# A change to a kernel

A Trainium2 kernel in raw Bass. Each change is traced through the code before it is run; then its result is given, and at the end why.

## The inputs

From the reference program:

~~~python
kernel_name = 'mk_xattn_ffn_d1_seqx_r8_f024b9'
~~~

The reference program's inputs, by name, type and shape:

~~~text
x: float32 [8, 256, 256]
ctx_512: float32 [8, 64, 64]
L0_xattn_Wq: float32 [256, 256]
L0_xattn_Wkv_expand: float32 [512, 64]
L0_xattn_Wout: float32 [256, 256]
L0_ffn_w1: float32 [1024, 256]
L0_ffn_g1: float32 [256]
L0_ffn_w2: float32 [1024, 256]
L0_ffn_g2: float32 [256]
L0_ffn_w3: float32 [256, 1024]
L0_ffn_g3: float32 [1024]
~~~

## The kernel

This version passes the check below. Parts that the changes do not touch are left out, as marked.

~~~python
import concourse.bass as bass
from concourse import mybir
from contextlib import ExitStack
fp32 = mybir.dt.float32
bf16 = mybir.dt.bfloat16
i16 = mybir.dt.int16
ALU = mybir.AluOpType
ACT = mybir.ActivationFunctionType
AX = mybir.AxisListType
P = 128
ROUND = 1.5 * 2.0 ** 23
INT_BIAS = 0x4080
MASKED = -1.0e36
CLIP = 1e-4
def need(engine, semaphore, value):
    if isinstance(value, int) and value <= 0:
        return
    engine.wait_ge(semaphore, value)
def build_program(nc, x_d, xT_d, ctxT_d, wqT_d, wkvT_d, woutT_d, w1T_d, g1_d, w2T_d, g2_d, w3T_d, g3_d, out_d):
    B, S, D = x_d.shape
    L, _, _, SK = ctxT_d.shape
    H = g3_d.shape[0]
    NH = 16
    HD = D // NH
    TB = S // P
    DC = D // P
    HC = H // P
    HPC = NH // DC
    PR = HPC // 2
    BD = TB * D
    NT = B * TB
    WN = H * D // P
    BLK = WN // P
    stack = ExitStack()
    with stack:
        def sb(name, shape, dt=fp32):
            return stack.enter_context(nc.sbuf_tensor(name, shape, dt))
        def bank(name, columns=512):
            return stack.enter_context(nc.psum_tensor(name, [P, columns], fp32))
        def sem(name):
            return stack.enter_context(nc.semaphore(name))
# ... lines 42 to 69 left out
        probs = sb("probs", [P, TB, NH * SK])
# ... lines 71 to 101 left out
        scores_done, max_ready, shifted, probs_ready, sums_ready, recip_ready = map(sem, (
            "scores_done", "max_ready", "shifted", "probs_ready", "sums_ready", "recip_ready"))
        recip_wide, half_of_set, half_ready = sem("recip_wide"), sem("half_of_set"), sem("half_ready")
        pT_done, pT_ready, pv_done, rT_done, rT_ready, attnT_ready = map(sem, (
            "pT_done", "pT_ready", "pv_done", "rT_done", "rT_ready", "attnT_ready"))
# ... lines 107 to 111 left out
        AHEAD = 6
        def from_(b, first):
            return not isinstance(b, int) or b >= first
        def late(b):
            return isinstance(b, int) and AHEAD <= b < B
        def live(b):
            return not isinstance(b, int) or b < B
# ... lines 119 to 160 left out
        up1_done, up2_done, gate_ready, hh_ready, sq_ready, c_ready, cm_ready = map(sem, (
            "up1_done", "up2_done", "gate_ready", "hh_ready", "sq_ready", "c_ready", "cm_ready"))
        bound_ready, w_down_ready, ms_ready, r_ready, mh_ready, rmh_ready, qsh_ready, dqh_ready = map(sem, (
            "bound_ready", "w_down_ready", "ms_ready", "r_ready", "mh_ready", "rmh_ready", "qsh_ready", "dqh_ready"))
        qh_ready, hT_done, hT_ready, down_done, y_ready = map(sem, (
            "qh_ready", "hT_done", "hT_ready", "down_done", "y_ready"))
        stored = (sem("stored_even"), sem("stored_odd"))
        last_c_ready = sem("last_c_ready")
        def low_half(ap):
            return ap.bitcast(bf16).rearrange("p (n two) -> p n two", two=2)[:, :, 0]
        def schedule(engine, slot):
            for T in range(1, 3 * TB):
                slot(T, T % TB, T // TB)
            with engine.Fori(3, B - 2) as j:
                for t in range(TB):
                    slot(TB * j + t, t, j)
            for T in range(NT - 2 * TB, NT + 3):
                slot(T, T % TB, T // TB)
        def live_tile(T):
            return not isinstance(T, int) or 0 <= T < NT
        def last_tile(T):
            return isinstance(T, int) and T == NT - 1
        def tile_cols(b, t, n=D):
            return bass.ds(b * BD + t * D, n)
        with nc.Block() as block:
            @block.sync
            def _(sp):
                def load_x(b0, n):
                    return sp.dma_start(
                        x_sb[:, b0 * BD:(b0 + n) * BD].rearrange("p (n d) -> p n d", d=D),
                        x_d[b0:b0 + n].rearrange("b (t p) d -> p (b t) d", p=P))
                def load_xT(b0, n):
                    return sp.dma_start(xT[:, b0:b0 + n, :, :], xT_d[:, b0:b0 + n, :, :])
# ... lines 194 to 196 left out
                def load_w(i, w):
                    sp.dma_start(w_in[:, i * WN:(i + 1) * WN], w).then_inc(w_ld[i], 16)
# ... lines 199 to 208 left out
                def store(T, t):
                    need(sp, y_ready, T + 1)
                    sp.dma_start(out_d.rearrange("b s d -> (b s) d")[bass.ds(T * P, P), :],
                                 y[:, t, :]).then_inc(stored[t], 16)
# ... lines 213 to 218 left out
            def _(pool):
# ... lines 220 to 241 left out
                                base=SK - 1, pattern=[[0, 1]], channel_multiplier=-1)
                g.affine_select(out=key_half[:, 1:2], in_=key_half[:, 1:2], compare_op=ALU.is_ge, fill=0.0,
                                base=-SK, pattern=[[0, 1]], channel_multiplier=1)
                pool.wait_ge(ones_set, 5)
                g.affine_select(out=head_of[:], in_=head_of[:], compare_op=ALU.is_ge, fill=0.0, base=HD - 1,
                                pattern=[[HD, HPC]], channel_multiplier=-1).then_inc(const_set, 1)
                def row_scales(wave, b, n):
                    cols = slice(b * TB, (b + n) * TB)
                    pool.wait_ge(stats_done, b + n)
                    g.tensor_tensor(out=ln_ve[:, cols], in0=ln_mv[:, cols, 1], in1=ln_eps[:, cols],
                                    op=ALU.add).then_inc(ve_done, 1)
                    pool.wait_ge(ve_done, wave)
                    g.tensor_tensor(out=ln_rstd[:, cols], in0=ln_ve[:, cols], in1=neg_half[:, cols],
                                    op=ALU.pow).then_inc(rstd_done, 1)
                def keys(b):
                    need(pool, scores_done, b)
                    g.tensor_tensor(
                        out=k_pair[:], in0=kT[:, :, bass.ds(b * SK, SK)].unsqueeze(2).to_broadcast([P, DC, 2, SK]),
                        in1=half_of[:].unsqueeze(1).unsqueeze(3).to_broadcast([P, DC, 2, SK]),
                        op=ALU.mult).then_inc(kp_ready, 1)
                def values(b):
                    need(pool, pv_done, b)
                    v = v_all[:].rearrange("p b d -> p (b d)")[:, bass.ds(b * D, D)]
                    g.tensor_tensor(
                        out=v_pair[:], in0=v.rearrange("p (n h d) -> p n h d", h=2, d=HD),
                        in1=key_half[:].unsqueeze(1).unsqueeze(3).to_broadcast([P, 2 * PR, 2, HD]),
                        op=ALU.mult).then_inc(vp_ready, 1)
                pool.wait_ge(const_set, 3)
                row_scales(1, 0, 1)
                pool.wait_ge(kT_set, 2)
                pool.wait_ge(half_of_set, 1)
                keys(0)
                row_scales(2, 1, 2)
                keys(1)
                pool.wait_ge(v_set, 1)
                values(0)
                ath_step = [0]
                def step(instruction):
                    ath_step[0] += 1
                    instruction.then_inc(ath_steps, 1)
                    pool.wait_ge(ath_steps, ath_step[0])
                sq, poly, log, diff = (w_tmp[:, n, :] for n in range(4))
                def arctanh_terms():
                    pool.wait_ge(ws_ready, 1)
                    step(g.tensor_scalar(w_ln[:, 0, :], w_s[:], 1.0, None, ALU.add))
                    g.tensor_scalar(w_ln[:, 1, :], w_s[:], -1.0, 1.0, ALU.mult, ALU.add).then_inc(ln_in, 1)
                    step(g.tensor_tensor(out=sq, in0=w_s[:], in1=w_s[:], op=ALU.mult))
                    step(g.tensor_scalar(poly, sq, 2.0 / 13, 2.0 / 11, ALU.mult, ALU.add))
                    for n in (9, 7, 5, 3, 1):
                        step(g.tensor_tensor(out=poly, in0=poly, in1=sq, op=ALU.mult))
                        step(g.tensor_scalar(poly, poly, 2.0 / n, None, ALU.add))
                    step(g.tensor_tensor(out=poly, in0=poly, in1=w_s[:], op=ALU.mult))
                def log_branch():
                    pool.wait_ge(ln_out, 1)
                    pool.wait_ge(small_ready, 1)
                    step(g.tensor_tensor(out=log, in0=w_ln[:, 0, :], in1=w_ln[:, 1, :], op=ALU.subtract))
                    step(g.tensor_tensor(out=diff, in0=poly, in1=log, op=ALU.subtract))
                    step(g.tensor_tensor(out=diff, in0=diff, in1=w_small[:], op=ALU.mult))
                    step(g.tensor_tensor(out=diff, in0=log, in1=diff, op=ALU.add))
                    g.tensor_scalar(w_ath[:], diff, 0.5 / 127, None, ALU.mult).then_inc(ath_ready, 1)
                    pool.wait_ge(ath_ready, 1)
                    g.tensor_scalar(w_down[:], w_ath[:, 2:3], CLIP / 127, None, ALU.mult).then_inc(w_down_ready, 1)
                def half_sums(b):
                    need(pool, sums_ready, b)
                    for t in range(TB):
                        need(pool, probs_ready, 2 * b + t + 1)
                        e = probs[:, t, :].rearrange("p (n h k) -> p n h k", h=2, k=SK // 2)
                        last = g.tensor_tensor(out=half_sum[:, t, :, :], in0=e[:, :, 0, :], in1=e[:, :, 1, :],
                                               op=ALU.add)
                    last.then_inc(half_ready, 1)
                def factor(b):
                    need(pool, b_stats, b + 1)
                    g.tensor_tensor(out=fb_ve[:], in0=fb_mv[:, :, 1], in1=one_eps[:], op=ALU.mult).then_inc(b_ve, 1)
                    need(pool, b_ve, 2 * b + 1)
                    g.tensor_tensor(out=fb_ve[:], in0=fb_ve[:], in1=eps_eps[:], op=ALU.add).then_inc(b_ve, 1)
                    need(pool, b_ve, 2 * b + 2)
                    g.tensor_tensor(out=fb_a[:, bass.ds(b * TB, TB)], in0=fb_ve[:], in1=neg_half[:, 0:TB],
                                    op=ALU.pow).then_inc(b_a, 1)
                    need(pool, b_a, b + 1)
                    g.tensor_tensor(out=fb_bound[:], in0=fb_a[:, bass.ds(b * TB, TB)], in1=over_clip[:],
                                    op=ALU.mult).then_inc(fbb_ready, 1)
                def token_scale(b):
                    need(pool, rmx_ready, b + 1)
                    need(pool, fbb_ready, b + 1)
                    need(pool, qx_ready, 2 * b)
                    for t in range(TB):
                        last = g.tensor_scalar(qs_x[:, t, :], rm_x[:, t, :], 127.0, fb_bound[:, t:t + 1], ALU.mult, ALU.min)
                    last.then_inc(qsx_ready, 1)
                def scaled(b):
                    need(pool, xc_ready, b + 1)
                    need(pool, qx_ready, 2 * b)
                    for t in range(TB):
                        last = g.tensor_tensor(out=u[:, t, :, :],
                                               in0=xc[:, t, :].unsqueeze(1).to_broadcast([P, 2, D]),
                                               in1=g12[:], op=ALU.mult)
                    last.then_inc(u_ready, 1)
                def iteration(j):
                    if from_(j, 3):
                        token_scale(j - 3)
                    if from_(j, 1):
                        values(j)
                    if from_(j, 2):
                        factor(j - 2)
                    if live(j + 2):
                        keys(j + 2)
                    if from_(j, 2):
                        scaled(j - 2)
                    if live(j + 1):
                        half_sums(j + 1)
                def gained(T, t):
                    need(pool, hh_ready, T + 1)
                    g.tensor_tensor(out=c_h[:, t, :], in0=hh[:, t, :], in1=g3b[:], op=ALU.mult).then_inc(c_ready, 1)
                def scales(T, t, b):
                    now, before = slice(t, t + 1), slice(1 - t, 2 - t)
                    if live_tile(T - 1):
                        need(pool, cm_ready, T)
                        need(pool, bound_ready, T)
                    if live_tile(T):
                        need(pool, sq_ready, T + 1)
                        g.tensor_tensor(out=ms_h[:, now], in0=sum_sq[:, now], in1=rms_eps[:],
                                        op=ALU.add).then_inc(ms_ready, 1)
                    if live_tile(T - 1):
                        g.tensor_scalar(m_h[:, before], c_max[:, before], bound_h[:, before], 127.0, ALU.mult,
                                        ALU.max).then_inc(mh_ready, 1)
                    if live_tile(T):
                        need(pool, ms_ready, T + 1)
                        g.tensor_tensor(out=r_h[:, now], in0=ms_h[:, now], in1=neg_half[:, 0:1],
                                        op=ALU.pow).then_inc(r_ready, 1)
                    if live_tile(T - 1):
                        need(pool, mh_ready, T)
                        need(pool, y_ready, T - 2)
                        g.tensor_tensor(out=dq_h[:, before], in0=m_h[:, before], in1=w_down[:],
                                        op=ALU.mult).then_inc(dqh_ready, 1)
                    if live_tile(T):
                        need(pool, r_ready, T + 1)
                        need(pool, boundx_ready, b + 1)
                        g.tensor_tensor(out=bound_h[:, now], in0=r_h[:, now], in1=bound_x[:, bass.ds(2 * T + 1, 1)],
                                        op=ALU.mult).then_inc(bound_ready, 1)
                def slot(T, t, b):
                    if live_tile(T) and not last_tile(T):
                        gained(T, t)
                    if t == 0 and late(b + AHEAD):
                        factor(b + AHEAD)
                        scaled(b + AHEAD)
                    scales(T, t, b)
                    if t == 1 and late(b + AHEAD):
                        token_scale(b + AHEAD)
                half_sums(0)
                row_scales(3, 3, 2)
                iteration(0)
                row_scales(4, 5, B - 5)
                pool.wait_ge(v_set, 4)
                pool.wait_ge(g_ld, 48)
                iteration(1)
                arctanh_terms()
                iteration(2)
                iteration(3)
                log_branch()
                for j in range(4, B - 1):
                    iteration(j)
                token_scale(4)
                values(7)
                factor(5)
                scaled(5)
                token_scale(5)
                slot(0, 0, 0)
                schedule(pool, slot)
            @block.tensor
            def _(pe):
                def transpose(out, in_, n=P):
                    return nc.tensor.matmul(out, in_, ident[0:n, 0:n], is_transpose=True, start=True, stop=True)
                pe.wait_ge(ident_set, 1)
                def values_of(b, bank_):
                    for n in range(2):
                        last = nc.tensor.matmul(bank_[:, n * D:(n + 1) * D], ctxT[:, b + n, :, :],
                                                wkvT[:, D:2 * D], start=True, stop=True)
                    last.then_inc(v_done, 1)
                def query(b):
                    need(pe, rT_ready, b - 2)
                    for oc in range(DC):
                        for kc in range(DC):
                            last = nc.tensor.matmul(bank5[:, oc * S:(oc + 1) * S], wqT[:, kc, oc * P:(oc + 1) * P],
                                                    xT[:].rearrange("p b c s -> p (b c s)")[:, bass.ds((b * DC + kc) * S, S)], start=(kc == 0), stop=(kc == DC - 1))
                    last.then_inc(q_done, 1)
                def scores(b):
                    need(pe, shifted, 2 * b)
                    for r in range(PR):
                        nc.tensor.matmul(wide[:, r * 512:r * 512 + 2 * P], ident_h[:], mask_h[:],
                                         start=True, stop=True)
                    need(pe, qT_ready, b + 1)
                    need(pe, kp_ready, b + 1)
                    for t in range(TB):
                        for c in range(DC):
                            for r in range(PR):
                                rows, at = slice(32 * r, 32 * r + 32), r * 512 + (t * DC + c) * P
                                last = nc.tensor.matmul(wide[:, at:at + P], qT[rows, c, t * P:(t + 1) * P],
                                                        k_pair[rows, c, :, :], start=(t == 1), stop=True,
                                                        skip_group_check=True)
                    last.then_inc(scores_done, 1)
                def probs_T(b, t):
                    need(pe, probs_ready, 2 * b + t + 1)
                    for g in range(2):
                        need(pe, pT_ready, 4 * b + 2 * t + g - 1)
                        for i in range(PR):
                            n = g * PR + i
                            last = transpose(halves[g][:, i * P:(i + 1) * P], probs[:, t, n * P:(n + 1) * P])
                        last.then_inc(pT_done, 1)
                def weigh(b):
                    need(pe, pT_ready, 4 * b + 4)
                    need(pe, vp_ready, b + 1)
                    need(pe, bank4_free, b)
                    for c in range(DC):
                        for r in range(PR):
                            last = nc.tensor.matmul(bank4[32 * r:32 * r + 32, c * S:(c + 1) * S],
                                                    v_pair[:, c * PR + r, :, :], probsT[:, c * PR + r, :],
                                                    start=True, stop=True)
                    last.then_inc(pv_done, 1)
                def recip_T(b):
                    need(pe, recip_wide, b + 1)
                    if live(b + 2):
                        need(pe, qT_ready, b + 3)
                    for c in range(DC):
                        for t in range(TB):
                            last = transpose(bank5[:, c * S + t * P:c * S + (t + 1) * P], recip_w[:, t, c * P:(c + 1) * P])
                    last.then_inc(rT_done, 1)
                def project(b):
                    need(pe, attnT_ready, b + 1)
                    for t in range(TB):
                        for c in range(DC):
                            last = nc.tensor.matmul(bank4[:, t * D:(t + 1) * D], attnT[:, c, t * P:(t + 1) * P],
                                                    woutT[:, c, :], start=(c == 0), stop=(c == DC - 1))
                    last.then_inc(wo_done, 1)
                def keep_warm(n):
                    for _ in range(n):
                        nc.tensor.matmul(wide[:, 1536:1536 + P], ones[:], ones[:], start=True, stop=True)
                pe.wait_ge(const_set, 1)
                keep_warm(8)
                pe.wait_ge(wq_ld, 16)
                for kc in range(DC):
                    last = nc.tensor.matmul(bank7[:, 0:D], ones[:], wqT[:, kc, :], start=(kc == 0), stop=(kc == DC - 1))
                last.then_inc(wq_summed, 1)
                pe.wait_ge(ctx_ld, 16)
                pe.wait_ge(wkv_ld, 16)
                for c in range(DC):
                    last = nc.tensor.matmul(wide[:, (2 + c) * 512:(3 + c) * 512], wkvT[:, c * P:(c + 1) * P],
                                            ctxT[:, :, 0, :], start=True, stop=True)
                last.then_inc(kT_done, 1)
                pe.wait_ge(xT0_in, 16)
                pe.wait_ge(wq_centred, 1)
                query(0)
                pe.wait_ge(kT_set, 2)
                pe.wait_ge(cast_set, 1)
                pe.wait_ge(const_set, 3)
                scores(0)
                pe.wait_ge(xT12_in, 16)
                query(1)
                values_of(0, bank4)
                values_of(2, bank7)
                pe.wait_ge(v_set, 1)
                values_of(4, bank4)
                def transposed(bank_, q, n):
                    return nc.tensor.matmul(bank_[:].bitcast(bf16)[:, n * P:(n + 1) * P], low_half(q), ident_h[:],
                                            is_transpose=True, start=True, stop=True)
                def tokens_T(b, bank_):
                    need(pe, xqT_ready, b)
                    for t in range(TB):
                        need(pe, qx_ready, 2 * b + t + 1)
                        for w in range(2):
                            for c in range(DC):
                                last = transposed(bank_, q_x[:, t, w, c * P:(c + 1) * P], (t * 2 + w) * DC + c)
                    last.then_inc(xT_done, 1)
                def weight_sum():
                    need(pe, rT_ready, 1)
                    pe.wait_ge(abs_done, 3)
                    nc.tensor.matmul(bank5[:, 0:3], ones[:], abs_sum[:], start=True, stop=True).then_inc(wsum_done, 1)
                def iteration(j):
                    if live(j + 1):
                        scores(j + 1)
                    if j == 0:
                        pe.wait_ge(v_set, 2)
                    probs_T(j, 0)
                    if j == 0:
                        values_of(6, bank5)
                    if from_(j, 3):
                        need(pe, rT_ready, j)
                        tokens_T(j - 3, bank5)
                    if from_(j, 1):
                        project(j - 1)
                    probs_T(j, 1)
                    if j == 0:
                        pe.wait_ge(v_set, 4)
                    if j == 1:
                        weight_sum()
                        pe.wait_ge(ws_ready, 1)
                    if from_(j, 3):
                        need(pe, xqT_ready, j - 2)
                    if live(j + 2):
                        query(j + 2)
                    weigh(j)
                    recip_T(j)
                iteration(0)
                pe.wait_ge(wout_ld, 16)
                pe.wait_ge(xT_in, 16)
                iteration(1)
                for j in range(2, B - 1):
                    iteration(j)
                pe.wait_ge(tern_ready, 3)
                def xqT_cols(T, n):
                    return xqT[:].rearrange("p t n k -> p (t n k)")[:, bass.ds((T * 2 * DC + n) * P, P)]
                def up(T, t, b, w):
                    if w == 0:
                        need(pe, xqT_ready, b + 1)
                        need(pe, gate_ready, T)
                    else:
                        need(pe, hh_ready, T)
                    w_cols = wT[:, w * WN:(w + 1) * WN].rearrange("p (c h) -> p c h", c=DC)
                    for n in range(H // 512):
                        for c in range(DC):
                            last = nc.tensor.matmul(wide[:, (w * 2 + n) * 512:(w * 2 + n + 1) * 512],
                                                    xqT_cols(T, w * DC + c), w_cols[:, c, n * 512:(n + 1) * 512],
                                                    start=(c == 0), stop=(c == DC - 1))
                    last.then_inc((up1_done, up2_done)[w], 1)
                def hidden_T(T, t):
                    need(pe, qh_ready, T + 1)
                    need(pe, hT_ready, T - 1)
                    for n in range(HC):
                        last = transposed(hT_banks[t], q_h[:, t, n * P:(n + 1) * P], n)
                    last.then_inc(hT_done, 1)
                def down(T, t):
                    need(pe, hT_ready, T + 1)
                    if isinstance(T, int) and T in (1, 3):
                        pe.wait_ge(xqT_ready, AHEAD + 1 + T // 2)
                    need(pe, y_ready, T - 1)
                    w_cols = wT[:, 2 * WN:3 * WN].rearrange("p (n d) -> p n d", d=D)
                    for n in range(HC):
                        last = nc.tensor.matmul(down_banks[t][:, 0:D], hT[:, t, n, :], w_cols[:, n, :],
                                                start=(n == 0), stop=(n == HC - 1))
                    last.then_inc(down_done, 1)
                def slot(T, t, b):
                    if live_tile(T + 1):
                        up(T + 1, 1 - t, b + t, 1)
                    if live_tile(T + 2):
                        up(T + 2, t, b + 1, 0)
                    if live_tile(T - 2):
                        down(T - 2, t)
                    if live_tile(T - 1):
                        hidden_T(T - 1, 1 - t)
                    if t == 0 and late(b + AHEAD - 1) and b > 0:
                        need(pe, y_ready, 2 * (b - 1))
                        tokens_T(b + AHEAD - 1, bank7)
# ... lines 592 to 609 left out
                def query_copy(b):
                    need(act, q_done, b + 1)
                    need(act, scores_done, b)
                    a.copy(qT[:].rearrange("p c s -> p (c s)"), bank5[:]).then_inc(qT_ready, 1)
                def probs_T_copy(b, t):
                    for g in range(2):
                        need(act, pT_done, 4 * b + 2 * t + g + 1)
                        a.copy(probsT[:, g * PR:(g + 1) * PR, t * P:(t + 1) * P],
                               halves[g][:].rearrange("p (n s) -> p n s", s=P)).then_inc(pT_ready, 1)
                def recip_widen(b):
                    need(act, recip_ready, b + 1)
                    a.copy(recip_w[:].rearrange("p t (n d) -> p (t n) d", d=HD),
                           recip[:].rearrange("p t n -> p (t n)").unsqueeze(2).to_broadcast(
                               [P, TB * NH, HD])).then_inc(recip_wide, 1)
                def recip_T_copy(b):
                    need(act, rT_done, b + 1)
                    a.copy(recipT[:].rearrange("p c s -> p (c s)"), bank5[:]).then_inc(rT_ready, 1)
                def exponentials(b, t):
                    need(act, shifted, 2 * b + t + 1)
                    a.activation(probs[:, t, :], probs[:, t, :], ACT.Exp,
                                 scale=ln_rstd[:, bass.ds(2 * b + t, 1)]).then_inc(probs_ready, 1)
                def abs_sums(i):
                    a.activation(wT[:, bass.ds(i * WN, WN)], w_in[:, bass.ds(i * WN, WN)], ACT.Abs,
                                 accum_out=abs_sum[:, bass.ds(i, 1)]).then_inc(abs_done, 1)
                def weight_sums(i):
                    act.wait_ge(w_ld[i], 16)
                    abs_sums(i)
                def weight_tanh(i):
                    a.activation(w_in[:, bass.ds(i * WN, WN)], w_in[:, bass.ds(i * WN, WN)], ACT.Tanh,
                                 scale=w_inv[:, bass.ds(i, 1)]).then_inc(tanh_ready, 1)
# ... lines 640 to 643 left out
                def values_copy(b, bank_):
                    act.wait_ge(v_done, b // 2 + 1)
                    a.copy(v_all[:, b:b + 2, :].rearrange("p b d -> p (b d)"), bank_[:]).then_inc(v_set, 1)
# ... lines 647 to 655 left out
                def quantise(b):
                    need(act, u_ready, b + 1)
                    need(act, qsx_ready, b + 1)
                    need(act, xT_done, b)
                    for t in range(TB):
                        for w in range(2):
                            last = a.activation(q_x[:, t, w, :], u[:, t, w, :], ACT.Identity,
                                                scale=qs_x[:, t, w:w + 1], bias=round_c[:, 0:1])
                        last.then_inc(qx_ready, 1)
                def tokens_T_copy(b, bank_):
                    need(act, xT_done, b + 1)
                    n = TB * 2 * DC * P
                    a.activation(xqT[:].rearrange("p t n k -> p (t n k)")[:, bass.ds(b * n, n)], bank_[:].bitcast(i16),
                                 ACT.Identity, bias=round_c[:, 1:2]).then_inc(xqT_ready, 1)
                def iteration(j):
                    if from_(j, 2):
                        recip_T_copy(j - 1)
                    if from_(j, 3):
                        quantise(j - 3)
                    recip_widen(j)
                    probs_T_copy(j, 0)
                    if from_(j, 3):
                        tokens_T_copy(j - 3, bank5)
                    if live(j + 1):
                        exponentials(j + 1, 0)
                    probs_T_copy(j, 1)
                    if live(j + 1):
                        exponentials(j + 1, 1)
                    if live(j + 2):
                        query_copy(j + 2)
# ... lines 686 to 695 left out
                recip_T_copy(0)
                weight_sums(2)
                iteration(1)
                act.wait_ge(inv_ready, 1)
                weight_tanh(0)
                act.wait_ge(rstd_done, 4)
                iteration(2)
                weight_tanh(1)
                act.wait_ge(ln_in, 1)
                a.activation(w_ln[:], w_ln[:], ACT.Ln).then_inc(ln_out, 1)
                iteration(3)
                weight_tanh(2)
                for j in range(4, 6):
                    iteration(j)
                def silu(T, t, b):
                    need(act, up1_done, T + 1)
                    need(act, dqx_ready, b + 1)
                    a.activation(gate[:, t, :], wide[:, 0:H], ACT.Silu,
                                 scale=dq_x[:, bass.ds(2 * T, 1)]).then_inc(gate_ready, 1)
                def square(T, t, b):
                    need(act, hh_ready, T + 1)
                    need(act, rootx_ready, b + 1)
                    a.activation(sq_junk[:, t, :], hh[:, t, :], ACT.Square, scale=root_x[:, bass.ds(2 * T + 1, 1)],
                                 accum_out=sum_sq[:, t:t + 1]).then_inc(sq_ready, 1)
                def hidden_T_copy(T, t):
                    need(act, hT_done, T + 1)
                    a.activation(hT[:, t, :, :].rearrange("p n k -> p (n k)"), hT_banks[t][:].bitcast(i16), ACT.Identity,
                                 bias=round_c[:, 1:2]).then_inc(hT_ready, 1)
                def slot(T, t, b):
                    if live_tile(T + 1):
                        silu(T + 1, 1 - t, b + t)
                    if live_tile(T):
                        square(T, t, b)
                    if t == 0 and late(b + AHEAD - 1) and b > 0:
                        quantise(b + AHEAD - 1)
                    if t == 1 and late(b + AHEAD - 1) and b > 0:
                        tokens_T_copy(b + AHEAD - 1, bank7)
                    if live_tile(T - 2):
                        hidden_T_copy(T - 2, t)
                recip_T_copy(5)
                quantise(3)
                recip_widen(6)
                probs_T_copy(6, 0)
                tokens_T_copy(3, bank5)
                probs_T_copy(6, 1)
                exponentials(7, 0)
                recip_T_copy(6)
                exponentials(7, 1)
                silu(0, 0, 0)
                probs_T_copy(7, 0)
                probs_T_copy(7, 1)
                quantise(4)
                recip_widen(7)
                silu(1, 1, 0)
                recip_T_copy(7)
                tokens_T_copy(4, bank7)
                square(0, 0, 0)
                quantise(5)
                tokens_T_copy(5, bank7)
                schedule(act, slot)
            @block.vector
            def _(dve):
                v = nc.vector
                def measure(b):
                    for t in range(TB):
                        v.bn_stats(ln_bn[:, TB * b + t, :], x_sb[:, tile_cols(b, t)]).then_inc(bn_done, 1)
                    need(dve, bn_done, 2 * b + 2)
                def aggregate(b):
                    for t in range(TB):
                        last = v.bn_aggr(ln_mv[:, TB * b + t, :], ln_bn[:, TB * b + t, :])
                    last.then_inc(stats_done, 1)
                def by_head(ap, t):
                    return ap[:].rearrange("p (r t n k) -> p r t n k", r=PR, t=TB, k=SK)[:, :, t, :, :]
                def by_pair(ap):
                    return ap.rearrange("p (r n) -> p r n", r=PR)
                def maximum(b, t):
                    need(dve, scores_done, b + 1)
                    v.tensor_reduce(out=by_pair(row_max[:, t, :]), in_=by_head(wide, t), op=ALU.max,
                                    axis=AX.X).then_inc(max_ready, 1)
                def shift(b, t):
                    need(dve, max_ready, 2 * b + t + 1)
                    need(dve, pT_done, 4 * b - 2 + 2 * t if not isinstance(b, int) or b else 0)
                    v.tensor_tensor(probs[:, t, :].rearrange("p (r n k) -> p r n k", r=PR, k=SK), by_head(wide, t),
                                    by_pair(row_max[:, t, :]).unsqueeze(3).to_broadcast([P, PR, 2 * DC, SK]),
                                    ALU.subtract).then_inc(shifted, 1)
                def sums(b):
                    need(dve, half_ready, b + 1)
                    v.tensor_reduce(out=row_sum[:], in_=half_sum[:], op=ALU.add, axis=AX.X).then_inc(sums_ready, 1)
                    need(dve, sums_ready, b + 1)
                    need(dve, recip_wide, b)
                    v.reciprocal(recip[:], row_sum[:]).then_inc(recip_ready, 1)
                def divide(b):
                    need(dve, pv_done, b + 1)
                    need(dve, rT_ready, b + 1)
                    v.tensor_tensor(attnT[:].rearrange("p c s -> p (c s)"), bank4[:],
                                    recipT[:].rearrange("p c s -> p (c s)"), ALU.mult).then_inc(attnT_ready, 1)
                def residual(b):
                    need(dve, wo_done, b + 1)
                    cols = bass.ds(b * BD, BD)
                    v.tensor_tensor(x_sb[:, cols], bank4[:], x_sb[:, cols], ALU.add).then_inc(bank4_free, 1)
                def ternary(i):
                    need(dve, tanh_ready, i + 1)
                    v.tensor_scalar(wT[:, i * WN:(i + 1) * WN], w_in[:, i * WN:(i + 1) * WN], ROUND, ROUND, ALU.add,
                                    ALU.subtract).then_inc(tern_ready, 1)
                dve.wait_ge(ident_set, 1)
                v.tensor_copy(ident_h[:], ident[:]).then_inc(cast_set, 1)
                dve.wait_ge(const_set, 3)
                v.tensor_reduce(out=half_of[:], in_=head_of[:].rearrange("p (r h) -> p h r", h=2), op=ALU.add,
                                axis=AX.X).then_inc(half_of_set, 1)
                dve.wait_ge(wq_summed, 1)
                v.scalar_tensor_tensor(out=wqT[:], in0=bank7[:, 0:D].unsqueeze(1).to_broadcast([P, DC, D]),
                                       scalar=-1.0 / D, in1=wqT[:], op0=ALU.mult, op1=ALU.add).then_inc(wq_centred, 1)
                dve.wait_ge(kT_done, 1)
                v.tensor_scalar(kT[:, 0, :], wide[:, 1024:1536], float(HD) ** -0.5, None, ALU.mult).then_inc(kT_set, 1)
                dve.wait_ge(x0_in, 16)
                measure(0)
                aggregate(0)
                dve.wait_ge(x12_in, 16)
                for b in (1, 2):
                    measure(b)
                    aggregate(b)
                maximum(0, 0)
                maximum(0, 1)
                shift(0, 0)
                shift(0, 1)
                def measure_sum(b):
                    for t in range(TB):
                        v.bn_stats(fb_bn[:, t, :], x_sb[:, tile_cols(b, t)]).then_inc(b_bn, 1)
                    need(dve, b_bn, 2 * b + 2)
                def aggregate_sum(b):
                    for t in range(TB):
                        last = v.bn_aggr(fb_mv[:, t, :], fb_bn[:, t, :])
                    last.then_inc(b_stats, 1)
                def centre(b):
                    need(dve, b_stats, b + 1)
                    for t in range(TB):
                        last = v.tensor_scalar(xc[:, t, :], x_sb[:, tile_cols(b, t)], fb_mv[:, t, 0:1], None,
                                               ALU.subtract)
                    last.then_inc(xc_ready, 1)
                def token_max(b):
                    need(dve, u_ready, b + 1)
                    v.tensor_reduce(out=u_max[:, bass.ds(b * 2 * TB, 2 * TB)].rearrange("p (t w) -> p t w", w=2), in_=u[:],
                                    op=ALU.max, axis=AX.X, apply_absolute_value=True).then_inc(u_max_ready, 1)
                def token_recip(b):
                    need(dve, u_max_ready, b + 1)
                    need(dve, qsx_ready, b)
                    v.reciprocal(rm_x[:].rearrange("p t w -> p (t w)"),
                                 u_max[:, bass.ds(b * 2 * TB, 2 * TB)]).then_inc(rmx_ready, 1)
                def dequant(b, n):
                    dve.wait_ge(u_max_ready, b + n)
                    dve.wait_ge(b_a, b + n)
                    tiles, cols = slice(b * TB, (b + n) * TB), slice(b * 2 * TB, (b + n) * 2 * TB)
                    v.tensor_tensor(m_x[:, tiles, :], u_max[:, cols].rearrange("p (t w) -> p t w", w=2),
                                    fb_a[:, tiles].unsqueeze(2).to_broadcast([P, n * TB, 2]), ALU.mult).then_inc(mx_ready, n)
                    dve.wait_ge(mx_ready, b + n)
                    v.scalar_tensor_tensor(out=dq_x[:, cols].rearrange("p (t w) -> p t w", w=2), in0=m_x[:, tiles, :],
                                           scalar=CLIP, in1=w_ath[:, 0:2].unsqueeze(1).to_broadcast([P, n * TB, 2]),
                                           op0=ALU.max, op1=ALU.mult).then_inc(dqx_ready, n)
                    dve.wait_ge(dqx_ready, b + n)
                    v.tensor_scalar(root_x[:, cols], dq_x[:, cols], float(H) ** -0.5, None,
                                    ALU.mult).then_inc(rootx_ready, n)
                    v.tensor_scalar(bound_x[:, cols], dq_x[:, cols], 127 / CLIP, None,
                                    ALU.mult).then_inc(boundx_ready, n)
                def iteration(j):
                    front = from_(j, 2)
                    sums(j)
                    if from_(j, 1):
                        divide(j - 1)
                    maximum(j + 1, 0)
                    maximum(j + 1, 1)
                    shift(j + 1, 0)
                    if from_(j, 1):
                        residual(j - 1)
                        need(dve, bank4_free, j)
                    shift(j + 1, 1)
                    if isinstance(j, int) and j == B - 2:
                        divide(j)
                    if from_(j, 1):
                        measure_sum(j - 1)
                    if front:
                        token_max(j - 2)
                    elif from_(j, 1):
                        need(dve, b_bn, 2)
                    if from_(j, 1):
                        aggregate_sum(j - 1)
                        centre(j - 1)
                    if front:
                        token_recip(j - 2)
                def weight_scales():
                    dve.wait_ge(wsum_done, 1)
                    v.tensor_scalar(w_s[:], bank5[:, 0:3], 1.0 / (H * D), None, ALU.mult).then_inc(ws_ready, 1)
                    dve.wait_ge(ws_ready, 1)
                    v.tensor_scalar(w_small[:], w_s[:], 0.25, None, ALU.is_lt).then_inc(small_ready, 1)
                    v.tensor_scalar(w_inv[:], w_s[:], 1e-8, None, ALU.add).then_inc(inv_step, 1)
                    dve.wait_ge(inv_step, 1)
                    v.reciprocal(w_inv[:], w_inv[:]).then_inc(inv_ready, 1)
                dve.wait_ge(x_in, 16)
                for b in (3, 4):
                    measure(b)
                    aggregate(b)
                sums(0)
                maximum(1, 0)
                maximum(1, 1)
                shift(1, 0)
                shift(1, 1)
                for b in range(5, B):
                    measure(b)
                    aggregate(b)
                iteration(1)
                weight_scales()
                iteration(2)
                ternary(0)
                iteration(3)
                ternary(1)
                iteration(4)
                ternary(2)
                iteration(5)
                dve.wait_ge(ath_ready, 1)
                dequant(0, 4)
                iteration(6)
                def gated(T, t):
                    need(dve, gate_ready, T + 1)
                    need(dve, up2_done, T + 1)
                    v.tensor_tensor(hh[:, t, :], gate[:, t, :], wide[:, H:2 * H], ALU.mult).then_inc(hh_ready, 1)
                def gained(T, t):
                    need(dve, hh_ready, T + 1)
                    v.tensor_tensor(c_h[:, t, :], hh[:, t, :], g3b[:], ALU.mult).then_inc(last_c_ready, 1)
                def quantise_hidden(T, t):
                    need(dve, qsh_ready, T + 1)
                    need(dve, hT_done, T - 1)
                    v.tensor_scalar(q_h[:, t, :], c_h[:, t, :], qs_h[:, t:t + 1], ROUND + INT_BIAS, ALU.mult,
                                    ALU.add).then_inc(qh_ready, 1)
                def hidden_max(T, t):
                    if last_tile(T):
                        dve.wait_ge(last_c_ready, 1)
                    else:
                        need(dve, c_ready, T + 1)
                    v.tensor_reduce(out=c_max[:, t:t + 1], in_=c_h[:, t, :], op=ALU.max, axis=AX.X,
                                    apply_absolute_value=True).then_inc(cm_ready, 1)
                def hidden_recip(T, t):
                    need(dve, cm_ready, T + 1)
                    v.reciprocal(rm_h[:, t:t + 1], c_max[:, t:t + 1]).then_inc(rmh_ready, 1)
                def hidden_scale(T, t):
                    one = slice(t, t + 1)
                    need(dve, rmh_ready, T + 1)
                    need(dve, bound_ready, T + 1)
                    v.tensor_scalar(qs_h[:, one], rm_h[:, one], 127.0, bound_h[:, one], ALU.mult, ALU.min).then_inc(qsh_ready, 1)
                def finish(T, t, b):
                    need(dve, down_done, T + 1)
                    need(dve, dqh_ready, T + 1)
                    need(dve, stored[t], 16 * b)
                    v.scalar_tensor_tensor(out=y[:, t, :], in0=down_banks[t][:, 0:D], scalar=dq_h[:, t:t + 1],
                                           in1=x_sb[:, bass.ds(T * D, D)], op0=ALU.mult,
                                           op1=ALU.add).then_inc(y_ready, 1)
                def slot(T, t, b):
                    front, measured = t == 1 and late(b + AHEAD), t == 0 and late(b + AHEAD) and T > 0
                    a = b + AHEAD
                    if live_tile(T) and not (isinstance(T, int) and T == 0):
                        gated(T, t)
                    if last_tile(T):
                        gained(T, t)
                    if live_tile(T - 1):
                        hidden_max(T - 1, 1 - t)
                    if front:
                        token_max(a)
                        token_recip(a)
                    if measured:
                        measure_sum(a)
                    if live_tile(T - 3):
                        finish(T - 3, 1 - t, b - 2 + t)
                    if measured:
                        aggregate_sum(a)
                    if measured:
                        centre(a)
                    if live_tile(T - 1):
                        hidden_recip(T - 1, 1 - t)
                    if live_tile(T - 1):
                        hidden_scale(T - 1, 1 - t)
                        quantise_hidden(T - 1, 1 - t)
                    if front:
                        dequant(a, 1)
                sums(7)
                residual(6)
                dequant(4, 1)
                gated(0, 0)
                need(dve, bank4_free, 7)
                measure_sum(6)
                token_max(5)
                token_recip(5)
                divide(7)
                aggregate_sum(6)
                centre(6)
                dequant(5, 1)
                slot(0, 0, 0)
                residual(7)
                need(dve, bank4_free, 8)
                schedule(dve, slot)
def _layouts(x, ctx, wq, wkv, wout, w1, g1, w2, g2, w3, g3):
    import numpy as np
    def chunks(w):
        return w.T.reshape(w.shape[1] // P, P, w.shape[0]).transpose(1, 0, 2)
    def by_pair(w):
        return w.reshape(*w.shape[:-1], 4, 2, 32).swapaxes(-2, -3).reshape(w.shape)
    D = x.shape[2]
    wkvT = wkv.T
    return {
        "x": x,
        "xT": x.reshape(x.shape[0], x.shape[1], D // P, P).transpose(3, 0, 2, 1),
        "ctxT": np.repeat(ctx.transpose(2, 0, 1)[:, :, None, :], 2, axis=2),
        "wqT": by_pair(chunks(wq)),
        "wkvT": np.concatenate([by_pair(wkvT[:, :D]), wkvT[:, D:]], axis=1),
        "woutT": chunks(wout),
        "w1T": chunks(w1).reshape(P, -1), "g1": g1,
        "w2T": chunks(w2).reshape(P, -1), "g2": g2,
        "w3T": chunks(w3).reshape(P, -1), "g3": g3,
    }
_INS = ["x", "ctx_512", "L0_xattn_Wq", "L0_xattn_Wkv_expand", "L0_xattn_Wout", "L0_ffn_w1", "L0_ffn_g1",
        "L0_ffn_w2", "L0_ffn_g2", "L0_ffn_w3", "L0_ffn_g3"]
def kernel(**inputs):
    import numpy as np
    import concourse.bacc as bacc
    from concourse.bass_utils import run_bass_kernel_spmd
    nc = bacc.Bacc("TRN2", target_bir_lowering=False, num_devices=1)
    arrays, args = {}, []
    for name, a in _layouts(*(np.asarray(inputs[name]) for name in _INS)).items():
        a = np.ascontiguousarray(a)
        arrays[f"in_{name}"] = a
        args.append(nc.dram_tensor(f"in_{name}", a.shape, mybir.dt.from_np(a.dtype), kind="ExternalInput").ap())
    out = nc.dram_tensor("out", inputs["x"].shape, fp32, kind="ExternalOutput").ap()
    build_program(nc, *args, out)
    r = run_bass_kernel_spmd(nc, [arrays], core_ids=[0])
    return r.results[0]["out"]
~~~

## The check

Each version is built for the chip and then run in the instruction-level simulator with its race detector on. The run must end, and the outputs must be finite and agree with the reference within bounds. A version can fail by a data race, a semaphore race, a deadlock, NaN or inf, wrong values, a read of memory that it has not written, or a refusal by the build. The simulator fills memory that was never written with NaN and refuses most reads of bytes that still belong to an earlier tile. The race detector takes semaphore waits and drains, with what follows from them, as order. Queue order serves between TensorE's matmuls and transposes, except in the row-tile case below; on another engine it does not order a compute instruction's write after an earlier compute instruction's read, whatever the distance. It also counts as data races, when nothing orders them, two engines on one PSUM bank and 32-partition quadrant, reads included; two matmuls from different row tiles of one tiling mode into one bank and quadrant; and two Pool instructions in which different Q7 cores both read or both write the same 16 partitions, the cores being counted from each operand's start partition. A wait on an engine's compute instruction covers its earlier compute instructions. Most reads of SBUF or PSUM bytes last written under another tensor's name are refused, padding included.

## Change 1, to the kernel above

~~~diff
--- before.py
+++ after.py
@@ -404,6 +404,7 @@
                 factor(5)
                 scaled(5)
                 token_scale(5)
+                pool.wait_ge(w_down_ready, 1)
                 slot(0, 0, 0)
                 schedule(pool, slot)
             @block.tensor
@@ -858,12 +859,12 @@
                                     ALU.mult).then_inc(boundx_ready, n)
                 def iteration(j):
                     front = from_(j, 2)
-                    sums(j)
                     if from_(j, 1):
                         divide(j - 1)
                     maximum(j + 1, 0)
+                    shift(j + 1, 0)
+                    sums(j)
                     maximum(j + 1, 1)
-                    shift(j + 1, 0)
                     if from_(j, 1):
                         residual(j - 1)
                         need(dve, bank4_free, j)
~~~

### Trace

1. The diff, hunk by hunk.
 - Pool: `pool.wait_ge(w_down_ready, 1)` is added before `slot(0, 0, 0)`; it touches only the semaphore `w_down_ready`.
 - Vector `iteration(j)`: `sums(j)` moves from first place to after `shift(j + 1, 0)`, and `shift(j + 1, 0)` moves ahead of `maximum(j + 1, 1)`. This touches `half_sum`, `row_sum`, `recip`, the PSUM tensor `wide`, `probs[:, 0, :]`, `max_ready`, `shifted`, `half_ready`, `sums_ready` and `recip_ready`.

2. Can the new Pool wait hang? Its producer is the last line of `log_branch()`, `.then_inc(w_down_ready, 1)`. `log_branch()` is called after `iteration(3)`, well ahead on the same queue. The value 1 is reached with no help from later code. The wait also covers the `w_down` read in `scales`. It is harmless.

3. Do the counts still match the new Vector order? For j=1: `maximum(2,0)` raises `max_ready` to 5, and `shift(2,0)` needs 2·2+0+1 = 5. `maximum(2,1)` raises it to 6, which `shift(2,1)` needs. For j=6: 15 and 16. `shifted` still rises t=0 first, then t=1, so `exponentials` sees the same meaning. The counts hold.

4. Does `shift(j+1,0)` before `sums(j)` close a cycle? The shift waits on `pT_done` of 4(j+1)-2 = 4j+2, which is 6 for j=1. That is `probs_T(j,0)` on the PE, whose second half needs `pT_ready` of 4j, given by `probs_T_copy(j-1,1)`. It also needs `probs_ready` 2j+1, from `exponentials(j,0)` in ACT's previous iteration. Neither depends on `recip_ready` of j+1, which `sums(j)` gives to `recip_widen(j)`.
 `scores(j+1)` needs `shifted` 2j+2, `qT_ready` j+2 and `kp_ready` j+2, all from work of iteration j-1. `divide(j-1)` needs `rT_ready` j, which goes back to `sums(j-1)`. ACT stalls longer in `recip_widen(j)`, but nothing the shift needs lies behind it. No cycle appears.

5. Which waits left with the old place of `sums(j)`? Its first line is `need(dve, half_ready, b + 1)`. The producer is Pool's `half_sums(b)`, which reads `e = probs[:, t, :]` for t=0 and t=1 and increments `half_ready` on the last instruction. In the old order the Vector engine had waited on `half_ready` j+1 before `shift(j+1,0)` overwrote `probs[:, 0, :]`. Now the shift comes first. Is the Pool read of batch j ordered before that write by something else?

6. The case j=1: `shift(2,0)` writes `probs[:, 0, :]`, and `half_sums(1)`, the last call in Pool's `iteration(0)`, reads it. The Vector engine's knowledge before the write:
 - `sums(0)` waited for `half_ready` 1, which is `half_sums(0)` only.
 - `divide(0)` waits on `pv_done` 1 and `rT_ready` 1; these lead to `recip_wide` 1 and again to `half_ready` 1, and to `values(0)`.
 - `maximum(2,0)` waits on `scores_done` 3, hence `kp_ready` 3, which is `keys(2)`. In Pool `iteration(0)`, `keys(j + 2)` stands before `half_sums(j + 1)`, so it covers nothing of `half_sums(1)`.
 - `pT_done` 6 orders the PE's transposes of `probs`, and `probs_ready` orders ACT's writing; neither waits for Pool's read.
 No path reaches `half_ready` 2.

7. A middle trip, j=4: `shift(5,0)` against `half_sums(4)` in Pool `iteration(3)`. Vector's last Pool evidence is `token_max(1)` (`u_ready` 2) from `scaled(1)` in that iteration, and `keys(5)`; both precede `half_sums(4)`. Pool's following `token_scale(1)` and `values(4)` feed `quantise(1)` and `weigh(4)`, and PE issues `scores(5)` and `probs_T(4,0)` before using either. Last trip, j=6: `shift(7,0)` against `half_sums(6)`, with `keys(7)` again earlier than the read. The same gap stands throughout.

8. Is `probs[:, 1, :]` exposed too? `shift(j+1,1)` follows `sums(j)`, so its wait on `half_ready` j+1 still holds. Only t=0 is open. The `wide` reads stay on one engine, and `scores(j+2)` still waits for both shifts.

9. The two accesses are on different engines, and the Trainium skill's architecture overview states that engines run in parallel with semaphores as their only order. An overwritten `probs` would also corrupt the sums, but the missing order exists on every schedule, from j=1 on. The forecast is a data race on `probs[:, 0, :]` between Pool's read in `half_sums` and Vector's write in `shift`.

Verdict before the run: it fails with a data race (chance of passing: 4 in 100).

### Result

The version failed with a data race.

~~~text
RaceCondition: Single-core race (core 0)
WRITE(probs) without proper synchronization with prior op READ(probs) which is Pool instruction #37, but this WRITE is only synchronized with Pool instructions through #36.
Prior Instruction I-150 :  PL TensorTensor wait:S[probs_ready]>=3 out=[dt.float32@half_sum_set:[[1024, 128], [1, 512]]] in=[dt.float32@probs_set:[[2048, 128], [64, 16], [1, 32]], dt.float32@probs_set+32:[[2048, 128], [64, 16], [1, 32]]] op=AluOpType.add 
Current Instruction I-2250 : DVE TensorTensor wait:S[pT_done]>=6 out=[dt.float32@probs_set:[[2048, 128], [1, 1024]]] in=[dt.float32@wide_set:[[2048, 128], [512, 4], [1, 256]], dt.float32@row_max_set:[[32, 128], [1, 16], [0, 64]]] op=AluOpType.subtract  update:S[shifted]++1
~~~

## Trying a fix

Steps 5 to 7 found this. Pool #37, waiting on `probs_ready` 3, is the t=0 read of `half_sums(1)`; the Vector write waiting on `pT_done` 6 is `shift(2, 0)`, ordered only through Pool #36. It needs `half_ready` 2, generally j + 1, first.

~~~diff
--- before.py
+++ after.py
@@ -863,4 +863,5 @@
                         divide(j - 1)
                     maximum(j + 1, 0)
+                    need(dve, half_ready, j + 1)
                     shift(j + 1, 0)
                     sums(j)
~~~

`half_ready` j + 1 comes from the last Pool instruction of `half_sums(j)`, so both reads precede the overwrite on every trip. Pool needs only `sums_ready` j and `probs_ready` 2j + 2 for it, both from earlier work, so no cycle closes. The next `half_ready` increment needs `sums(j)`, which follows the wait. No space is added. The remaining risk is a second fault from the reordering, since the run stopped at j=1; the printed waits show none. Chance of passing: 94 in 100.

The patched version passed the check.

The run confirms that the wait before `shift(j + 1, 0)` ends the race and closes no cycle; the patched version was not run on a chip. It cures the fault and keeps both moves, but gives up the overlap of that shift with `half_sums(j)`. The opening wait of `sums(j)` is now redundant there. The forecast's "needs only" fits `half_sums(j)` alone: Pool's queue must first pass other waits, such as `need(pool, scores_done, b)` in `keys`. The added Pool wait was not tested alone.

## Why change 1 failed

The deciding rule, from the architecture page of the Trainium skill, is that engines run in parallel and only semaphores order them. Before the change, the opening wait of `sums(j)`, `need(dve, half_ready, b + 1)`, stood ahead of the shift and protected `probs[:, 0, :]`. A chip could be harmed too: late Pool reads would add shifted scores of the next batch into the softmax sums. Not run on a chip.

The trace in hindsight. Step 5 found the lost wait and step 6 decided the case at j=1; the failing run bears both out. The counts of steps 3 and 6 recompute: `pT_done` 4·2-2+0 = 6, `max_ready` 5 and 6, `scores_done` 3, `kp_ready` 3.

Step 7 holds against the code: at j=4 the last `token_max` before the shift is `token_max(1)`, `scaled(1)` follows `keys(5)` in Pool's `iteration(3)`, and both precede `half_sums(4)`.

The failing run showed the race at j=1 only. The patched version ran to the end with `shift(j + 1, 0)` still ahead of `sums(j)`, which agrees with step 4 on the absence of a cycle and with step 8 on t=1.

To carry over. When an instruction that overwrites a buffer is moved ahead of a call, check whether a wait inside that call was what ordered another engine's earlier access to the buffer.
